# A change to a kernel

A Trainium2 kernel in raw Bass. Each change is traced through the code before it is run; then its result is given, and at the end why.

## The inputs

From the reference program:

~~~python
kernel_name = 'mk_flamingo_gated_d4_seqx_r8_3a62a4'
~~~

The reference program's inputs, by name, type and shape:

~~~text
x: float32 [16, 128, 256]
ctx_2048: float32 [16, 128, 256]
mask_Bx1xSxS_fk0: float32 [16, 1, 128, 128]
mask_BxS2_ik0: int32 [16, 128]
g_xattn: float32 [4]
g_ffn: float32 [4]
L0_xattn_Wq: float32 [128, 128]
L0_xattn_bq: float32 [128]
L0_xattn_Wk: float32 [32, 128]
L0_xattn_bk: float32 [32]
L0_xattn_Wv: float32 [32, 128]
L0_xattn_bv: float32 [32]
L0_xattn_Wo: float32 [128, 128]
L0_xattn_bo: float32 [128]
L0_ffn_gate_w: float32 [8, 256]
L0_ffn_expert_fc1: float32 [8, 176, 256]
L0_ffn_expert_fc2: float32 [8, 176, 256]
L0_ffn_expert_proj: float32 [8, 256, 176]
L0_ffn_shared_fc1: float32 [704, 256]
L0_ffn_shared_fc2: float32 [704, 256]
L0_ffn_shared_proj: float32 [256, 704]
L0_ffn_shared_gate_w: float32 [1, 256]
L1_xattn_Wq: float32 [256, 256]
L1_xattn_Wk: float32 [256, 256]
L1_xattn_Wv: float32 [256, 256]
L1_xattn_Wo: float32 [256, 256]
L1_xattn_gate: float32 [1, 32, 1, 1]
L1_ffn_gate_up_proj: float32 [4, 256, 512]
L1_ffn_down_proj: float32 [4, 256, 256]
L2_xattn_Wq: float32 [256, 256]
L2_xattn_bq: float32 [256]
L2_xattn_Wk: float32 [256, 256]
L2_xattn_bk: float32 [256]
L2_xattn_Wv: float32 [256, 256]
L2_xattn_bv: float32 [256]
L2_xattn_Wo: float32 [256, 256]
L2_xattn_bo: float32 [256]
L2_xattn_ln_gamma: float32 [256]
L2_xattn_ln_beta: float32 [256]
L2_xattn_residual_scale: float32 []
L2_ffn_w_gate: float32 [832, 256]
L2_ffn_w_up: float32 [832, 256]
L2_ffn_w_down: float32 [256, 832]
L3_xattn_Wq: float32 [256, 2048]
L3_xattn_Wk: float32 [256, 512]
L3_xattn_Wv: float32 [256, 512]
L3_xattn_Wo: float32 [2048, 256]
L3_xattn_q_norm_w: float32 [128]
L3_xattn_k_norm_w: float32 [128]
L3_ffn_gate_w: float32 [64, 256]
L3_ffn_gate_up_proj: float32 [64, 256, 192]
L3_ffn_down_proj: float32 [64, 96, 256]
L3_ffn_shared_gate_w: float32 [192, 256]
L3_ffn_shared_up_w: float32 [192, 256]
L3_ffn_shared_down_w: float32 [256, 192]
~~~

## The kernel

This version passes the check below. Parts that the changes do not touch are left out, as marked.

~~~python
# ... lines 1 to 4 stand in the diff
F32 = mybir.dt.float32
BF16 = mybir.dt.bfloat16
U32 = mybir.dt.uint32
I32 = mybir.dt.int32
ALU = mybir.AluOpType
ACT = mybir.ActivationFunctionType
AXX = mybir.AxisListType.X
P = 128
NB = 16
S = 128
D = 256
KD = D // P
BANK = 512
BLK = 4
NBLK = NB // BLK
PAIR = 2
# ... lines 21 to 26 left out
TERMS = ((0, 3, 0), (1, 2, 3), (2, 1, 5))
# ... lines 28 to 33 left out
H2, HD2 = 16, 16
# ... lines 35 to 41 left out
DX = D + 24
# ... lines 43 to 45 left out
COLS = 52800
A_AT, B_AT, WORK_AT = 8800, 22900, 34300
# ... lines 48 to 50 left out
    def up(self, by=1):
        self.total += by
        return self.sem, by
    def now(self):
        return self.sem, self.total
    def at(self, n):
        return self.sem, self.base + n
class Arena:
    def __init__(self, tensor, lo, hi):
        self.tensor, self.at, self.hi = tensor, lo, hi
    def f32(self, cols, rows=P):
        a = self.at
        self.at += cols
        if self.at > self.hi:
            raise RuntimeError(f"arena full: {self.at} > {self.hi}")
        return self.tensor[0:rows, a:a + cols]
    def bf16(self, cols, rows=P):
        return self.f32(-(-cols // 2), rows).bitcast(BF16)[:, 0:cols]
def split_cols(ap, k):
    return ap.rearrange("p (k n) -> p k n", k=k)
def chunks_of(src, k=KD):
# ... lines 72 to 75 left out
        self.sbuf = nc.alloc_sbuf_tensor("sbuf", [P, COLS], F32).ap()
# ... lines 77 to 80 left out
        self.X = [self.x_all[:, b * D:(b + 1) * D] for b in range(NB)]
# ... lines 82 to 87 left out
    def mark(self, name):
        if name not in self.marks:
            self.marks[name] = Mark(self.nc, name)
        mark = self.marks[name]
        mark.base = mark.total
        return mark
    def bank(self, i, n=1):
        return self.psum[:, i * BANK:(i + n) * BANK]
    def dram(self, name, shape, dtype):
        return self.nc.dram_tensor(name, shape, dtype, kind="Internal").ap()
def setup(m):
    nc, A = m.nc, m.A
    pe, dve, act, pool, sp = nc.tensor, nc.vector, nc.scalar, nc.gpsimd, nc.sync
# ... lines 101 to 105 left out
    m.chain = m.mark("dve_chain")
# ... lines 107 to 124 left out
def ln_stats(m, src, n, var_ready, ring=None):
    ring = ring or m.stats
    dve, chain, s = m.nc.vector, m.chain, ring[n % len(ring)]
# ... lines 128 to 132 left out
def ln_root(m, n, var_ready, rstd_ready, ring=None):
    ring = ring or m.stats
    pool, s = m.nc.gpsimd, ring[n % len(ring)]
    pool.wait_ge(*var_ready.at(n + 1))
    pool.tensor_tensor(s[:, 8:9], s[:, 8:9], m.half_neg, ALU.pow).then_inc(*rstd_ready.up())
def ln_apply(m, src, dst, n, rstd_ready, ring=None):
    ring = ring or m.stats
    dve, s = m.nc.vector, ring[n % len(ring)]
    dve.wait_ge(*rstd_ready.at(n + 1))
    return dve.tensor_scalar(dst, src, s[:, 6:7], s[:, 8:9], ALU.subtract, ALU.mult)
# ... lines 143 to 145 left out
        mem = self.mem = Arena(m.sbuf, B_AT, COLS)
        self.wo, self.bo = mem.f32(P), mem.f32(2)
        early = self.early = Arena(m.sbuf, COLS - 5508, COLS)
# ... lines 149 to 159 left out
        for dst, name in ((self.wk[:, 0:32], "l0_wkT"), (self.wk[:, 32:64], "l0_wkpT"), (self.cosk, "l0_cosk"), (self.sink, "l0_sink"), (self.bk, "l0_bk2"), (self.wv, "l0_wvT")):
# ... lines 161 to 163 left out
        A, sp = self.m.A, self.m.nc.sync
        for dst, name in ((self.wq, "l0_wqT"), (self.wqp, "l0_wqpT"), (self.cosq, "l0_cosq"), (self.sinq, "l0_sinq"), (self.bq, "l0_bq2")):
# ... lines 166 to 168 left out
        for dst, name in ((self.bo[:, 0:1], "l0_bo"), (self.wo, "l0_woT")):
# ... lines 170 to 172 left out
    pe, dve, act, pool, sp = nc.tensor, nc.vector, nc.scalar, nc.gpsimd, nc.sync
    w = m.l0a_weights
    mem, ctx_t, ctx_in = w.mem, w.ctx, w.ctx_in
# ... lines 176 to 178 left out
    early = w.early
# ... lines 180 to 183 left out
    v_t = [mem.f32(2 * G0 * 32) for _ in range(5)]
# ... lines 185 to 209 left out
    cleared, stacks_cleared = m.mark("cleared_by_dve"), m.mark("cleared_by_pool")
    var_ready, rstd_ready, xn_ready = m.mark("var_ready"), m.mark("rstd_ready"), m.mark("xn_ready")
    ctx_turned, ctx_kept = m.mark("ctx_turned"), m.mark("ctx_kept")
    q_made, q_read, q_roped = m.mark("q_projected"), m.mark("q_bank_read"), m.mark("q_roped")
    k_made, k_read, k_roped = m.mark("k_projected"), m.mark("k_bank_read"), m.mark("k_roped")
    v_made, v_ready = m.mark("v_projected"), m.mark("v_ready")
    q_hi, q_rest, q_mid, q_lo = (m.mark(f"q_{s}") for s in ("hi", "rest", "mid", "lo"))
    k_hi, k_rest, k_mid, k_lo = (m.mark(f"k_{s}") for s in ("hi", "rest", "mid", "lo"))
    scored, maxed, shifted, exped = (m.mark(s) for s in ("scored", "maxed", "diff_turned", "exped"))
    top_split, top_turned, top_kept = m.mark("sums_ready"), m.mark("sums_turned"), m.mark("xt_kept")
    valued, av_kept, av_turned, av_read = m.mark("valued"), m.mark("av_scaled"), m.mark("av_summed"), m.mark("av_read")
    out_turned, out_kept, projected, proj_read = m.mark("xn_turned"), m.mark("normed"), m.mark("projected"), m.mark("proj_read")
    x_done = m.x_l0a = m.mark("x_after_l0_attention")
# ... lines 223 to 244 left out
    def pe_queries(b):
        if b >= 3:
            pe.wait_ge(*ctx_kept.at(b + 1))
        pe.wait_ge(*xn_ready.at(b + 1))
        pe.matmul(q_bank(b)[:, 0:T0], wq, xn_t[b % 3], start=True, stop=True)
        pe.matmul(q_bank(b)[:, T0:2 * T0], wqp, xn_t[b % 3], start=True, stop=True).then_inc(*q_made.up())
    def pe_keys(b):
        if b >= 3:
            pe.wait_ge(*top_kept.at(b - 1))
        else:
            pe.wait_ge(*ctx_kept.at(b + 1))
        pe.matmul(k_bank(b)[0:32, 0:T0], wk[:, 0:32], ctx_t[b % 3], start=True, stop=True)
        pe.matmul(k_bank(b)[0:32, T0:2 * T0], wk[:, 32:64], ctx_t[b % 3], start=True, stop=True).then_inc(*k_made.up())
# ... lines 258 to 387 left out
        last = NB - 1
# ... lines 389 to 409 left out
    def dve_norm_stats(b):
        dve.wait_ge(*(m.x_in[b // BLK].at(16) if b else m.x_first_in))
        ln_stats(m, m.X[b], b, var_ready)
    def dve_norm(b):
        if b >= 3:
            dve.wait_ge(*q_made.at(b - 2))
        ln_apply(m, m.X[b], xn_t[b % 3], b, rstd_ready).then_inc(*xn_ready.up())
    def dve_rope_queries(b):
        q_a, q_b, _, _ = rope_room(b)
# ... lines 419 to 426 left out
        _, _, k_a, k_b = rope_room(b)
# ... lines 428 to 449 left out
        top, chain = top_t[b % 2], m.chain
# ... lines 451 to 577 left out
    def act_exp(u):
        b = u // 8
        act.wait_ge(*shifted.at(u + 1))
        if u >= 12:
            act.wait_ge(*valued.at(2 * ((u - 12) // 8) + 2))
        act.activation(e_t[u % 12], shift_bank[u % 2], ACT.Exp).then_inc(*exped.up())
# ... lines 584 to 650 left out
        q_a, q_b, _, _ = rope_room(b)
# ... lines 652 to 657 left out
        _, _, k_a, k_b = rope_room(b)
# ... lines 659 to 700 left out
        dst = dram[b].rearrange("(c d) (h t) -> c d h t", c=6, h=heads)[blocks].rearrange("n d h t -> (d h) n t")
# ... lines 702 to 711 left out
    def sp_load_stacks(b):
        if b >= 3:
            sp.wait_ge(*shifted.at(8 * (b - 3) + 8))
        sp.wait_ge(*q_out[b % 2].at(48 * (b // 2 + 1)))
        sp.dma_start(q_stack[b % 3][STACK:STACK + 48], q_dram[b]).then_inc(*q_in[b % 3].up(16))
        sp.wait_ge(*k_out[b % 2].at(48 * (b // 2 + 1)))
        sp.dma_start(k_stack[b % 3][STACK:STACK + 48], k_dram[b]).then_inc(*k_in[b % 3].up(16))
# ... lines 719 to 749 left out
        self.m, mem = m, Arena(m.sbuf, A_AT, B_AT)
# ... lines 751 to 754 left out
        self.loaded = m.mark("l0f_weights_loaded")
    def load_piece(self, i):
        A, sp, loaded = self.m.A, self.m.nc.sync, self.loaded
# ... lines 758 to 770 left out
def l0_ffn(m, ahead, room, wide):
    nc, A = m.nc, m.A
    pe, dve, act, pool, sp = nc.tensor, nc.vector, nc.scalar, nc.gpsimd, nc.sync
# ... lines 774 to 776 left out
    xn = ahead.f32(BLK * D)
# ... lines 778 to 781 left out
    th_t = [wide.f32(BANK) for _ in range(3)]
    h_t = [wide.f32(BANK) for _ in range(3)]
    sel_in, sel_ready = m.mark("l3_router_loaded"), m.mark("small_weights_ready")
    cleared = m.mark("slots_cleared")
    var_ready, rstd_ready, xn_ready = m.mark("f_var"), m.mark("f_rstd"), m.mark("xq_ready")
    xn_turned, xt_kept = m.mark("xq_turned"), m.mark("xq_kept")
# ... lines 788 to 790 left out
    x_done = m.x_l0f = m.mark("x_after_l0_ffn")
    upped, selected, projected = m.mark("f_upped"), m.mark("hq_ready"), m.mark("f_downed")
    tanhed, silued, up_read, gated = m.mark("f_tanhed"), m.mark("f_g_read"), m.mark("f_u_read"), m.mark("h_rounded")
    NV = NBLK * NF0
    acc = m.bank(6, 2)
    up_bank = [m.bank(2, 2), m.bank(4, 2)]
# ... lines 797 to 799 left out
        r, at, got = small[blk % 2], 0, {}
# ... lines 801 to 831 left out
        blk, f = divmod(v, NF0)
# ... lines 833 to 842 left out
        blk, f = divmod(v, NF0)
# ... lines 844 to 848 left out
    def pe_down(v):
        blk, f = divmod(v, NF0)
        M = rows[f]
# ... lines 852 to 879 left out
    def dve_norm_stats(blk):
        dve.wait_ge(*m.x_l0a.at(BLK * (blk + 1)))
        for i in range(BLK):
            ln_stats(m, m.X[blk * BLK + i], blk * BLK + i, var_ready)
    def dve_norm(blk):
        if blk:
            dve.wait_ge(*xn_turned.at(2 * blk))
        for i in range(BLK):
            n = blk * BLK + i
            ln_apply(m, m.X[n], xn[:, i * D:(i + 1) * D], n, rstd_ready).then_inc(*xn_ready.up())
    def dve_router_logits(blk):
        c, chain = cuts(blk), m.chain
# ... lines 892 to 898 left out
        c, chain = cuts(blk), m.chain
# ... lines 900 to 912 left out
        dve.tensor_copy(c["index"], c["idx"]).then_inc(*chain.up())
    def dve_router_combine(blk):
        c, chain = cuts(blk), m.chain
# ... lines 916 to 918 left out
        for k, dst in enumerate((c["comb"][:, :, 0:8], c["tmp"][:, :, 0:8])):
# ... lines 920 to 929 left out
        c, chain = cuts(blk), m.chain
# ... lines 931 to 948 left out
        M, h, th, up = rows[f], h_t[v % 3], th_t[v % 3], up_bank[v % 2]
# ... lines 950 to 958 left out
    def dve_add(blk):
        xs = m.x_all[:, blk * BLK * D:(blk + 1) * BLK * D]
        dve.wait_ge(*projected.at(NF0 * (blk + 1)))
        dve.scalar_tensor_tensor(xs, acc, m.gates[:, 4:5], xs, ALU.mult, ALU.add).then_inc(*x_done.up())
# ... lines 963 to 991 left out
    def act_keep_x(blk, k):
        act.wait_ge(*xn_turned.at(2 * blk + k + 1))
        if blk >= 2:
            act.wait_ge(*upped.at(NF0 * (blk - 1)))
        act.activation(xt_t[blk % 2][:, k], pro_bank, ACT.Copy).then_inc(*xt_kept.up())
# ... lines 997 to 1001 left out
    def act_tanh(v):
        M = rows[v % NF0]
# ... lines 1004 to 1016 left out
    def pool_roots(blk):
        for n in range(blk * BLK, blk * BLK + BLK):
            ln_root(m, n, var_ready, rstd_ready)
    def pool_program():
        for blk in range(1, NBLK):
# ... lines 1022 to 1037 left out
    stage.pe_turn_x, stage.pe_router, stage.pe_turn_combine, stage.pe_up, stage.pe_select = pe_turn_x, pe_router, pe_turn_combine, pe_up, pe_select
    stage.dve_clear, stage.dve_norm_stats, stage.dve_norm, stage.dve_select_weights = dve_clear, dve_norm_stats, dve_norm, dve_select_weights
    stage.dve_router_logits, stage.dve_router_top, stage.dve_router_combine = dve_router_logits, dve_router_top, dve_router_combine
    stage.dve_router_split, stage.dve_keep_combine, stage.dve_gate = dve_router_split, dve_keep_combine, dve_gate
    stage.act_keep_x, stage.act_router, stage.act_tanh = act_keep_x, act_router, act_tanh
    stage.pool_roots, stage.sp_load_iota, stage.sp_load_select = pool_roots, sp_load_iota, sp_load_select
# ... lines 1044 to 1046 left out
        self.m, mem = m, Arena(m.sbuf, B_AT, WORK_AT)
        self.wq, self.wk, self.wv = (split_cols(mem.f32(KD * D), KD) for _ in range(3))
        self.wo = split_cols(mem.f32(KD * D), KD)
        self.gu = mem.f32(E1 * KD * 2 * D).rearrange("p (e k n) -> p e k n", e=E1, k=KD)
# ... lines 1051 to 1054 left out
        self.loaded = m.mark("l1_weights_loaded")
    def load(self):
        A, sp, loaded = self.m.A, self.m.nc.sync, self.loaded
        for dst, name in ((self.wq, "l1_wq"), (self.wk, "l1_wk"), (self.wv, "l1_wv"), (self.wo, "l1_wo")):
            sp.dma_start(dst, chunks_of(A[name])).then_inc(*loaded.up(16))
        for dst, name in ((self.cos, "l1_cos"), (self.sin, "l1_sin"), (self.cosq, "l1_cosq"), (self.sinq, "l1_sinq")):
# ... lines 1061 to 1065 left out
def l1_attention(m):
    nc, A = m.nc, m.A
    pe, dve, act, pool, sp = nc.tensor, nc.vector, nc.scalar, nc.gpsimd, nc.sync
# ... lines 1069 to 1086 left out
    VW = 16
# ... lines 1088 to 1153 left out
    def pe_queries(pair):
        pe_take_pro(q_read, pair + 1)
        pe.wait_ge(*xt_kept.at(pair + 1))
        pe_project(w.wq, xt_t[pair % 2], q_made)
    def pe_keys(pair):
        pe_take_pro(k_read, pair + 1)
        pe_project(w.wk, xt_t[pair % 2], k_made)
# ... lines 1161 to 1276 left out
    def dve_norm_stats(pair):
        for i in range(PAIR):
            n = PAIR * pair + i
            ln_stats(m, m.X[n], n, var_ready)
    def dve_norm(pair):
        if pair:
            dve.wait_ge(*xn_turned.at(pair))
        for i in range(PAIR):
            n = PAIR * pair + i
            ln_apply(m, m.X[n], xn[:, i * D:(i + 1) * D], n, rstd_ready).then_inc(*xn_ready.up())
# ... lines 1287 to 1356 left out
    def dve_add(b):
        dve.wait_ge(*projected.at(b + 1))
        dve.scalar_tensor_tensor(m.X[b], pro_bank[:, 0:D], m.gates[:, 1:2], m.X[b], ALU.mult, ALU.add).then_inc(*x_done.up())
# ... lines 1360 to 1405 left out
    def act_keep_x(pair):
        act.wait_ge(*xn_turned.at(pair + 1))
        if pair >= 2:
            act.wait_ge(*v_made.at(2 * pair - 2))
        act.activation(xt_t[pair % 2], split_cols(pro_bank, KD), ACT.Copy).then_inc(*xt_kept.up())
# ... lines 1411 to 1415 left out
    def act_hi(n):
        pair, i = divmod(n, 3)
        act.wait_ge(*(a_kept.at(pair + 1), q_roped.at(2 * pair + 2), k_roped.at(2 * pair + 2))[i])
        if n >= 2:
            act.wait_ge(*parts_out[n % 2].at(64 * (n // 2)))
        act.activation(split_cols(part_t[n % 2], 3)[:, 0], val, ACT.Copy).then_inc(*p_hi.up())
    def act_mid(n):
        act.wait_ge(*p_rest.at(n + 1))
        act.activation(split_cols(part_t[n % 2], 3)[:, 1], tmp, ACT.Copy).then_inc(*p_mid.up())
# ... lines 1425 to 1435 left out
    def act_exp(i):
        if i >= 4:
            act.wait_ge(*valued.at(i // 2 - 1))
        for h in range(2):
            act.wait_ge(*turned.at(2 * i + h + 1))
            act.activation(e_t[i % 4][:, h * BANK:(h + 1) * BANK], turn_bank[:, h * BANK:(h + 1) * BANK], ACT.Exp).then_inc(*exped.up())
# ... lines 1442 to 1476 left out
    def pool_rest(n):
        pool.wait_ge(*p_hi.at(n + 1))
        pool.tensor_tensor(tmp, val, split_cols(part_t[n % 2], 3)[:, 0], ALU.subtract).then_inc(*p_rest.up())
    def pool_lo(n):
        pool.wait_ge(*p_mid.at(n + 1))
        pool.tensor_tensor(split_cols(part_t[n % 2], 3)[:, 2], tmp, split_cols(part_t[n % 2], 3)[:, 1], ALU.subtract).then_inc(*p_lo.up())
# ... lines 1483 to 1493 left out
    def pool_roots(pair):
        for i in range(PAIR):
            ln_root(m, PAIR * pair + i, var_ready, rstd_ready)
# ... lines 1497 to 1533 left out
    def sp_load_stack(b, kind):
# ... lines 1535 to 1543 left out
        for part, cnt, at in TERMS:
            dst = stack_raw[kind][b % ring].bitcast(BF16)[HD1 * at:HD1 * (at + cnt)]
            if kind == "q":
                src = parts_dram[kind][b, part].rearrange("(d h) t -> d (h t)", d=HD1).unsqueeze(0).broadcast_to([cnt, HD1, H1 * S])
            else:
                src = parts_dram[kind][b, 0:cnt].rearrange("i (d h) t -> i d (h t)", d=HD1)
# ... lines 1550 to 1554 left out
    def sp_program():
# ... lines 1556 to 1563 left out
        for p in range(-1, NPAIR):
# ... lines 1565 to 1586 left out
            if p + 2 < NPAIR:
                sp_store_parts(p + 2, "k")
    sp_program()
    dve_program()
# ... lines 1591 to 1597 stand in the diff
    HALF = NB * S // E1 // 2
    HB = NB // 2
    NUP = 2 * E1 * KD
    mem = Arena(m.sbuf, WORK_AT, COLS)
    xn_t = [mem.f32(BLK * D) for _ in range(2)]
    xT = mem.f32(KD * NB * S).rearrange("p (k e n) -> p k e n", k=KD, e=E1)
# ... lines 1604 to 1618 stand in the diff
    def pe_turn_x(blk):
        if blk < 2:
            pe.wait_ge(*xn_ready.at(BLK * (blk + 1)))
        else:
            pe.wait_ge(*late_ready.at(BLK * (blk - 1)))
        if blk:
            pe.wait_ge(*xt_kept.at(blk))
        for i in range(BLK):
            for k in range(KD):
                last = pe.transpose(turn_bank[:, (k * BLK + i) * P:(k * BLK + i + 1) * P], xn_t[blk % 2][:, i * D + k * P:i * D + (k + 1) * P], m.ident)
        last.then_inc(*xn_turned.up())
    def pe_up(g):
# ... lines 1631 to 1641 stand in the diff
        e = d % E1
        pe.wait_ge(*gated.at(2 * d + 2))
        if d >= 2:
            pe.wait_ge(*y_kept.at(d - 1))
        for c in range(KD):
            for k in range(KD):
                last = pe.matmul(down_bank[d % 2][:, c * HALF:(c + 1) * HALF], w.down[:, e, k, c * P:(c + 1) * P], h_t[d % 2][:, k], start=(k == 0), stop=(k == KD - 1))
# ... lines 1649 to 1656 stand in the diff
        last.then_inc(*y_turned.up())
    def pe_program():
        pe_turn_x(0)
        pe_turn_x(1)
        for g in range(NUP + 2):
# ... lines 1662 to 1664 left out
                pe_down((g - 3) // 2)
            if g == 5:
# ... lines 1667 to 1677 stand in the diff
            dve.wait_ge(*late_ready.at(n - len(m.stats) - HB + 1))
        ln_stats(m, m.X[n], n, var_ready)
    def dve_norm_apply(n):
        blk, i = divmod(n, BLK)
        ln_apply(m, m.X[n], xn_t[blk][:, i * D:(i + 1) * D], n, rstd_ready).then_inc(*xn_ready.up())
# ... lines 1683 to 1689 stand in the diff
        if d >= 2:
            dve.wait_ge(*downed.at(d - 1))
        dve.scalar_tensor_tensor(h_t[d % 2][:, c], th, 0.5, up[:, HALF:2 * HALF], ALU.mult, ALU.mult).then_inc(*gated.up())
    def dve_add(blk):
        xs = m.x_all[:, blk * BLK * D:(blk + 1) * BLK * D]
        dve.wait_ge(*y_turned.at(blk + 1))
        dve.scalar_tensor_tensor(xs, y_bank[blk], m.gates[:, 5:6], xs, ALU.mult, ALU.add).then_inc(*x_done.up())
    def dve_program():
# ... lines 1698 to 1704 left out
        for n in range(HB + 1, HB + BLK):
            dve_norm_stats(n)
        for g in range(NUP):
# ... lines 1708 to 1717 stand in the diff
        act.wait_ge(*xn_turned.at(blk + 1))
        dst = xT[:, :, :, blk * P:(blk + 1) * P].rearrange("p k e n -> p k n e")
        act.activation(dst, turn_bank.rearrange("p (k n e) -> p k n e", k=KD, e=E1), ACT.Copy).then_inc(*xt_kept.up())
    def act_tanh(g):
# ... lines 1722 to 1728 stand in the diff
        dst = yT[:, :, half * NB * S // 2:(half + 1) * NB * S // 2].rearrange("p k (n e) -> p k n e", e=E1)[:, :, :, e]
        act.activation(dst, split_cols(down_bank[d % 2], KD), ACT.Copy).then_inc(*y_kept.up())
    def act_program():
        act_keep_x(0)
        act_keep_x(1)
        for g in range(NUP + 2):
# ... lines 1735 to 1737 left out
                act_keep_y((g - 3) // 2)
            if g == 5:
# ... lines 1740 to 1745 stand in the diff
        if i == 0:
            pool.wait_ge(*xn_turned.at(blk - 1))
        pool.wait_ge(*rstd_ready.at(n + 1))
        pool.tensor_scalar(xn_t[blk % 2][:, i * D:(i + 1) * D], m.X[n], st[:, 6:7], st[:, 8:9], ALU.subtract, ALU.mult).then_inc(*late_ready.up())
    def pool_program():
        pool.wait_ge(*m.x_l1a.at(NB))
        for n in range(NB):
# ... lines 1753 to 1761 stand in the diff
    act_program()
    pool_program()
class L2Weights:
# ... lines 1765 to 1778 left out
    def load(self):
        A, sp, loaded = self.m.A, self.m.nc.sync, self.loaded
# ... lines 1781 to 1792 left out
class L3Weights:
# ... lines 1794 to 1801 left out
    def load_piece(self, i):
        A, sp, loaded = self.m.A, self.m.nc.sync, self.loaded
        if i < 2:
            sp.dma_start(self.wq[:, i], chunks_of(A["l3_wq"])[:, i]).then_inc(*loaded.up(16))
        elif i == 2:
            sp.dma_start(self.wk, chunks_of(A["l3_wk"])).then_inc(*loaded.up(16))
            sp.dma_start(self.wv, chunks_of(A["l3_wv"])).then_inc(*loaded.up(16))
            sp.dma_start(self.w[:, 0:2], A["l3_qkw"]).then_inc(*loaded.up(16))
# ... lines 1810 to 1832 stand in the diff
    s_t = [mem.f32(16) for _ in range(3)]
    th_t, h_t = ([raw.f32(F2) for _ in range(2)] for _ in range(2))
    ht_t = [raw.bf16(NF2 * P) for _ in range(2)]
    parts_dram = {n: m.dram(f"l2_{n}_parts", [NB, 3, D, S], BF16) for n in "kq"}
# ... lines 1837 to 1843 stand in the diff
    p_hi, p_rest, p_mid, p_lo = (m.mark(f"q_{s}") for s in ("hi", "rest", "mid", "lo"))
    v_made, v_ready = m.mark("v_projected"), m.mark("v_ready")
    scored, exped, clipped, valued = m.mark("scored"), m.mark("exped"), m.mark("maxed"), m.mark("valued")
    av_read, normed, projected, y_scaled = m.mark("av_read"), m.mark("normed"), m.mark("projected"), m.mark("proj_read")
# ... lines 1848 to 1851 left out
    f_scales, upped, tanhed, g_read, u_read = m.mark("f_scales"), m.mark("f_upped"), m.mark("f_tanhed"), m.mark("f_g_read"), m.mark("f_u_read")
    h_round, out_scale, hq_turned, ht_kept, downed = m.mark("h_rounded"), m.mark("hq_ready"), m.mark("diff_turned"), m.mark("ht_kept"), m.mark("f_downed")
    x_mid = m.mark("x_after_l2_attention")
    x_done = m.x_l2 = m.mark("x_after_l2_ffn")
# ... lines 1856 to 1859 left out
    KINDS = "kq"
    def halves(a):
        return split_cols(a, 2)[:, :, 0:HF2]
# ... lines 1863 to 1868 stand in the diff
            pe.wait_ge(*v_ready.at(2 * pair - 1))
        src = m.ctxT[:, :, pair * N:(pair + 1) * N]
# ... lines 1871 to 1874 left out
    def pe_turn_x(pair):
        pe.wait_ge(*k_read.at(pair + 1))
        pe.wait_ge(*xn_ready.at(PAIR * (pair + 1)))
# ... lines 1878 to 1881 left out
    def pe_queries(pair):
# ... lines 1883 to 1901 left out
    def pe_scores(u):
# ... lines 1903 to 1965 left out
    def pe_down(f):
        pe.wait_ge(*ht_kept.at(2 * f + 2))
        for i in range(NF2):
            M = min(P, F2 - i * P)
            last = pe.matmul(down_bank[:, 0:D], ht_t[f % 2][0:M, i * P:(i + 1) * P], w.q[2][0:M, i, :], start=(i == 0), stop=(i == NF2 - 1))
        last.then_inc(*downed.up())
    def pe_add_sums():
# ... lines 1973 to 1990 stand in the diff
                pe_project_out(y)
            if paired and i % 2 == 0:
                pe_queries(i // 2 + 1)
# ... lines 1994 to 2011 left out
            if i + 1 < NB:
                pe_scores(2 * i + 2)
# ... lines 2014 to 2029 stand in the diff
        dve.wait_ge(*chain.now())
        for n in range(3):
            flat = w.raw[n] if n < 2 else w.raw[n][:, 0:NF2 - 1]
            dve.tensor_reduce(wsum[:, n:n + 1], flat.rearrange("p k n -> p (k n)"), AXX, ALU.add, apply_absolute_value=True).then_inc(*chain.up())
        dve.tensor_reduce(wsum[0:F2 % P, 3:4], w.raw[2][0:F2 % P, NF2 - 1], AXX, ALU.add, apply_absolute_value=True).then_inc(*chain.up())
# ... lines 2035 to 2048 left out
    def dve_ternary(n, part, rows):
        src, dst = part(w.raw[n]), part(w.q[n])
        chain = m.chain
        dve.tensor_scalar(src, src, wscale[0:rows, 4 + n:5 + n], ROUND, ALU.mult, ALU.add).then_inc(*chain.up())
        dve.wait_ge(*chain.now())
        dve.tensor_scalar(src, src, ROUND, -1.0, ALU.subtract, ALU.max).then_inc(*chain.up())
        dve.wait_ge(*chain.now())
        dve.tensor_scalar(dst, src, 1.0, None, ALU.min).then_inc(*weights_ready.up())
    def dve_norm_stats(pair):
# ... lines 2058 to 2063 stand in the diff
    def dve_normalise(u):
        b, s = divmod(u, 2)
# ... lines 2066 to 2071 left out
        dve.reciprocal(R, T.rearrange("p (n r) -> p n r", r=32)[:, :, HD2]).then_inc(*m.chain.up())
        dve.wait_ge(*m.chain.now())
        dve.tensor_tensor(packed.rearrange("p (c j r) -> p j c r", j=2, r=HD2), T3[:, :, :, 0:HD2],
                          R.rearrange("p (j c) -> p j c", j=2).unsqueeze(3).broadcast_to([P, 2, 4, HD2]), ALU.mult).then_inc(*m.chain.up())
# ... lines 2076 to 2112 left out
    def dve_ffn_gate(f):
        th, h, chain = th_t[f % 2], h_t[f % 2], m.chain
# ... lines 2115 to 2134 left out
    def dve_ffn_add(f):
        dve.wait_ge(*out_scale.at(f + 1))
# ... lines 2137 to 2147 stand in the diff
            f, y = i - 3, i - 2
            if f >= 0:
# ... lines 2150 to 2175 left out
    def act_scale_weights():
        act.wait_ge(*w.loaded.now())
# ... lines 2178 to 2184 stand in the diff
        made, bias, scale, bank_read = ((k_made, w.bk, 1.0, k_read), (q_made, w.bq, 0.25, q_read))[i]
        val = val_t[j % 2][:, 0:KD * N]
        act.wait_ge(*made.at(pair + 1))
        if j == 1:
            act.wait_ge(*scaled.at(3))
# ... lines 2190 to 2197 left out
    def act_keep_x(pair):
        act.wait_ge(*xn_turned.at(pair + 1))
        if pair >= 2:
            act.wait_ge(*q_made.at(pair - 1))
        act.activation(xt_t[pair % 2], split_cols(pro_bank, KD), ACT.Copy).then_inc(*xt_kept.up())
    def act_hi(j):
        act.wait_ge(*(k_read, q_read)[j % 2].at(j // 2 + 1))
        if j >= 2:
            act.wait_ge(*parts_out[j % 2].at(64 * (j // 2)))
        act.activation(split_cols(part_t[j % 2], 3)[:, 0], val_t[j % 2][:, 0:KD * N], ACT.Copy).then_inc(*p_hi.up())
    def act_mid(j):
        act.wait_ge(*p_rest.at(j + 1))
        act.activation(split_cols(part_t[j % 2], 3)[:, 1], val_t[j % 2][:, KD * N:], ACT.Copy).then_inc(*p_mid.up())
# ... lines 2211 to 2215 left out
    def act_exp(u):
        b = u // 2
        act.wait_ge(*scored.at(u + 1))
        if u >= 4:
            act.wait_ge(*valued.at(u - 3))
        act.activation(d_t[u % 4], score_bank, ACT.Exp, bias=w.attb[:, b:b + 1], scale=w.att[:, b:b + 1]).then_inc(*exped.up())
# ... lines 2222 to 2226 left out
    def act_keep_xq(f):
        act.wait_ge(*xq_turned.at(f + 1))
        if f >= 2:
            act.wait_ge(*upped.at(2 * (f - 1)))
        act.activation(xq_t[f % 2], split_cols(xq_bank[:, 0:D], KD), ACT.Identity, bias=minus_round).then_inc(*xq_kept.up())
    def act_tanh(f):
        act.wait_ge(*upped.at(2 * f + 1))
        act.wait_ge(*f_scales.at(2 * f + 1))
        act.activation(split_cols(th_t[f % 2], 2), halves(g_bank), ACT.Tanh, scale=s_t[f % 3][:, 4:5]).then_inc(*tanhed.up())
    def act_keep_hq(f):
        full = (NF2 - 1) * P
        act.wait_ge(*hq_turned.at(f + 1))
        if f >= 2:
            act.wait_ge(*downed.at(f - 1))
# ... lines 2241 to 2265 stand in the diff
                act_bias(j)
                act_hi(j)
# ... lines 2268 to 2285 left out
    def pool_norm(pair):
        if pair:
            pool.wait_ge(*xn_turned.at(pair))
        for i in range(PAIR):
            n = PAIR * pair + i
# ... lines 2291 to 2296 stand in the diff
    def pool_rest(j):
        val, tmp = val_t[j % 2][:, 0:KD * N], val_t[j % 2][:, KD * N:]
        pool.wait_ge(*p_hi.at(j + 1))
        pool.tensor_tensor(tmp, val, split_cols(part_t[j % 2], 3)[:, 0], ALU.subtract).then_inc(*p_rest.up())
    def pool_lo(j):
        pool.wait_ge(*p_mid.at(j + 1))
        pool.tensor_tensor(split_cols(part_t[j % 2], 3)[:, 2], val_t[j % 2][:, KD * N:], split_cols(part_t[j % 2], 3)[:, 1], ALU.subtract).then_inc(*p_lo.up())
# ... lines 2304 to 2313 left out
    def pool_out_scale(f):
        def c(i):
            return s_t[f % 3][:, i:i + 1]
        pool.wait_ge(*h_round.at(f + 1))
# ... lines 2318 to 2336 stand in the diff
                pool_delta_root(y)
            if j < 2 * NPAIR:
                pool_rest(j)
            if f >= 0:
                pool_out_scale(f)
            if 0 <= y < NB:
                ln_root(m, y, f_var, f_rstd, ffn_stats)
            if j < 2 * NPAIR:
                pool_lo(j)
# ... lines 2346 to 2353 stand in the diff
    def sp_store_parts(j):
        pair, i = divmod(j, 2)
        p5 = part_t[j % 2].rearrange("p (i c b n) -> p i c b n", i=3, c=KD, b=PAIR)
        sp.wait_ge(*p_lo.at(j + 1))
        for t in range(PAIR):
# ... lines 2359 to 2391 stand in the diff
    act_program()
    pool_program()
# ... lines 2394 to 2404 left out
def l3_attention(m):
# ... lines 2406 to 2408 left out
    N = N2
    mem, low = Arena(m.sbuf, WORK_AT, COLS), Arena(m.sbuf, A_AT, B_AT)
    pick = mem.f32(32 * G3)
    xn = mem.f32(PAIR * D)
# ... lines 2413 to 2417 left out
    kT_t, v_t = ([low.f32(BANK) for _ in range(3)] for _ in range(2))
# ... lines 2419 to 2426 left out
    before_f, before, ones, zeros = mem.f32(P), mem.bf16(P), mem.bf16(P), mem.f32(DX)
# ... lines 2428 to 2434 left out
    pro_stats, route_stats = m.stats[0:4], m.stats[4:6]
    router_in, set_ready = m.mark("l3_router_loaded"), m.mark("l2_set")
    var_ready, rstd_ready, xn_ready = m.mark("var_ready"), m.mark("rstd_ready"), m.mark("xn_ready")
    xn_turned, xt_kept = m.mark("xn_turned"), m.mark("xt_kept")
# ... lines 2439 to 2441 left out
    k_turned, k_ready, v_made, v_ready = m.mark("k_roped"), m.mark("k_ready"), m.mark("v_projected"), m.mark("v_ready")
    scored, maxed, exped, normed = m.mark("scored"), m.mark("maxed"), m.mark("exped"), m.mark("normed")
    turned, e_kept, valued, o_kept = m.mark("diff_turned"), m.mark("e_kept"), m.mark("valued"), m.mark("av_read")
    projected = m.mark("projected")
    r_var, r_rstd, xr_ready, xr_turned, xrT_kept = (m.mark(n) for n in ("f_var", "f_rstd", "xq_ready", "xq_turned", "xq_kept"))
    logits_made, logits_max, logits_exp, sel_ready, ranked, rank_read = (m.mark(f"r_{s}") for s in ("logits", "shifted", "exp", "sel", "ranked", "rank_read"))
    x_done = m.x_l3a = m.mark("x_after_l3_attention")
# ... lines 2449 to 2498 left out
    def pe_keys(b):
        pe_take_misc(k_read, b + 1)
        for k in range(KD):
            last = pe.matmul(misc, m.ctxT[:, k, b * S:(b + 1) * S], w.wk[:, k, :], start=(k == 0), stop=(k == KD - 1))
        last.then_inc(*k_made.up())
# ... lines 2504 to 2626 left out
    def dve_norm_stats(pair):
        for i in range(PAIR):
            n = PAIR * pair + i
            ln_stats(m, m.X[n], n, var_ready, pro_stats)
    def dve_norm(pair):
        if pair:
            dve.wait_ge(*xn_turned.at(pair))
        for i in range(PAIR):
            n = PAIR * pair + i
            ln_apply(m, m.X[n], xn[:, i * D:(i + 1) * D], n, rstd_ready, pro_stats).then_inc(*xn_ready.up())
# ... lines 2637 to 2691 left out
    def dve_add(b):
        dve.wait_ge(*projected.at(b + 1))
        dve.scalar_tensor_tensor(m.X[b], out_bank[:, 0:D], m.gates[:, 3:4], m.X[b], ALU.mult, ALU.add).then_inc(*x_done.up())
# ... lines 2695 to 2791 left out
    def act_keep_x(pair):
        act.wait_ge(*xn_turned.at(pair + 1))
        if pair >= 2:
            act.wait_ge(*q_made.at(G3 * (pair - 1)))
        act.activation(xt_t[pair % 2], split_cols(misc, KD), ACT.Copy).then_inc(*xt_kept.up())
# ... lines 2797 to 3133 left out
    def act_keep_x(n):
        act.wait_ge(*turned.at(n + 1))
        if n >= 2:
            act.wait_ge(*upped.at(n - 1))
        act.activation(xeT_t[n % 2], x_bank[n % 2][:, 0:D], ACT.Copy).then_inc(*x_kept.up())
# ... lines 3139 to 3241 left out
def program(nc, A, out):
# ... lines 3243 to 3248 left out
    m.l1_weights = L1Weights(m)
    m.l2_weights = L2Weights(m)
# ... lines 3251 to 3257 stand in the diff
def constants():
    c = {"ident": np.eye(P, dtype=np.float32)}
# ... lines 3260 to 3264 left out
    scale = np.float32(1.0 / np.sqrt(HD0))
# ... lines 3266 to 3285 left out
def layout(i):
    a = {n: i[n] for n in ("x", "ctx_2048", "g_xattn", "g_ffn")}
    half = [(d + HD0 // 2) % HD0 for d in range(HD0)]
# ... lines 3289 to 3348 left out
~~~

## The check

Each version is built for the chip and then run in the instruction-level simulator with its race detector on. The run must end, and the outputs must be finite and agree with the reference within bounds. A version can fail by a data race, a semaphore race, a deadlock, NaN or inf, wrong values, a read of memory that it has not written, or a refusal by the build. The simulator fills memory that was never written with NaN and refuses most reads of bytes that still belong to an earlier tile.

## Change 1, to the kernel above

~~~diff
--- before.py
+++ after.py
@@ -1,4 +1,4 @@
-from contextlib import ExitStack
+from collections import namedtuple
 import numpy as np
 import concourse.bass as bass
 from concourse import mybir
@@ -1591,7 +1591,7 @@
     pe_program()
     act_program()
     pool_program()
-def l1_ffn(m):
+def l1_ffn(m, ahead):
     nc, A = m.nc, m.A
     pe, dve, act, pool, sp = nc.tensor, nc.vector, nc.scalar, nc.gpsimd, nc.sync
     w = m.l1_weights
@@ -1604,15 +1604,15 @@
     yT = split_cols(mem.f32(KD * NB * S), KD)
     th_t = [mem.f32(HALF) for _ in range(3)]
     h_t = [split_cols(mem.f32(KD * HALF), KD) for _ in range(2)]
-    var_ready, rstd_ready, xn_ready = m.mark("var_ready"), m.mark("rstd_ready"), m.mark("xn_ready")
-    late_ready, xn_turned, xt_kept = m.mark("y_affine"), m.mark("xn_turned"), m.mark("xt_kept")
-    upped, tanhed, silued, gated = m.mark("scored"), m.mark("exped"), m.mark("maxed"), m.mark("normed")
-    downed, y_kept, y_turned = m.mark("projected"), m.mark("ctx_kept"), m.mark("ctx_turned")
+    var_ready, rstd_ready, xn_ready = m.mark("a_maxed"), m.mark("l1_gate_ready"), m.mark("av_scaled")
+    late_ready, xn_turned, xt_kept = m.mark("top_kept"), m.mark("a_scored"), m.mark("a_kept")
+    upped, tanhed, silued, gated = m.mark("a_projected"), m.mark("diff_by_act"), m.mark("av_summed"), m.mark("mask_ready")
+    downed, y_kept, y_turned = m.mark("vs_projected"), m.mark("ctx_kept"), m.mark("ctx_turned")
     x_done = m.x_l1f = m.mark("x_after_l1_ffn")
-    up_bank = [m.bank(i) for i in range(4)]
+    up_bank = [m.bank(i) for i in range(3)]
     down_bank = [m.bank(4), m.bank(5)]
     turn_bank = m.bank(6, 2)
-    y_bank = [turn_bank, turn_bank, m.bank(0, 2), m.bank(2, 2)]
+    y_bank = [turn_bank, turn_bank, m.bank(4, 2), turn_bank]
     def job(g):
         half, h = divmod(g, E1 * KD)
         return (half, *divmod(h, KD))
@@ -1631,11 +1631,11 @@
         half, e, c = job(g)
         if g == 0 or g == NUP // 2:
             pe.wait_ge(*xt_kept.at(2 * half + 2))
-        if g >= 4:
-            pe.wait_ge(*gated.at(g - 3))
+        if g >= 3:
+            pe.wait_ge(*gated.at(g - 2))
         for n in range(2):
             for k in range(KD):
-                last = pe.matmul(up_bank[g % 4][:, n * HALF:(n + 1) * HALF], w.gu[:, e, k, n * D + c * P:n * D + (c + 1) * P], xT[:, k, e, half * HALF:(half + 1) * HALF],
+                last = pe.matmul(up_bank[g % 3][:, n * HALF:(n + 1) * HALF], w.gu[:, e, k, n * D + c * P:n * D + (c + 1) * P], xT[:, k, e, half * HALF:(half + 1) * HALF],
                                  start=(k == 0), stop=(k == KD - 1))
         last.then_inc(*upped.up())
     def pe_down(d):
@@ -1649,8 +1649,8 @@
         last.then_inc(*downed.up())
     def pe_turn_y(blk):
         pe.wait_ge(*y_kept.at(E1 * (blk // 2 + 1)))
-        if blk == 1:
-            pe.wait_ge(*x_done.at(1))
+        if blk % 2:
+            pe.wait_ge(*x_done.at(blk // 2 + 1))
         for i in range(BLK):
             for k in range(KD):
                 last = pe.transpose(y_bank[blk][:, (i * KD + k) * P:(i * KD + k + 1) * P], yT[:, k, (blk * BLK + i) * P:(blk * BLK + i + 1) * P], m.ident)
@@ -1667,11 +1667,20 @@
                 pe_turn_x(2)
             if g == 7:
                 pe_turn_x(3)
+            if g == 9:
+                ahead.pe_keys(0)
+            if g == 10:
+                pe_turn_y(0)
             if g == 12:
-                pe_turn_y(0)
+                pe_turn_y(1)
+            if g == 13:
+                ahead.pe_turn_x(0)
             if g == 14:
-                pe_turn_y(1)
+                ahead.pe_queries(0)
+            if g == 16:
+                ahead.pe_keys(1)
         pe_turn_y(2)
+        ahead.pe_turn_x(1)
         pe_turn_y(3)
     def dve_norm_stats(n):
         if n >= HB + len(m.stats):
@@ -1683,7 +1692,7 @@
     def dve_gate(g):
         half, e, c = job(g)
         d = g // 2
-        th, up = th_t[g % 3], up_bank[g % 4]
+        th, up = th_t[g % 3], up_bank[g % 3]
         dve.wait_ge(*tanhed.at(g + 1))
         dve.scalar_tensor_tensor(th, th, 1.0, up[:, 0:HALF], ALU.add, ALU.mult).then_inc(*silued.up())
         dve.wait_ge(*silued.at(g + 1))
@@ -1708,10 +1717,18 @@
             if g < BLK:
                 dve_norm_stats(HB + BLK + g)
             dve_gate(g)
+            if g == 8:
+                ahead.dve_set()
+            if g == 10:
+                dve_add(0)
+            if g == 11:
+                ahead.dve_norm_stats(0)
+                ahead.dve_norm(0)
+            if g == 12:
+                dve_add(1)
             if g == 13:
-                dve_add(0)
-            if g == 15:
-                dve_add(1)
+                ahead.dve_norm_stats(1)
+                ahead.dve_norm(1)
         for blk in range(2, NBLK):
             dve_add(blk)
     def act_keep_x(blk):
@@ -1722,7 +1739,7 @@
         act.wait_ge(*upped.at(g + 1))
         if g >= 3:
             act.wait_ge(*gated.at(g - 2))
-        act.activation(th_t[g % 3], up_bank[g % 4][:, 0:HALF], ACT.Tanh, scale=0.5).then_inc(*tanhed.up())
+        act.activation(th_t[g % 3], up_bank[g % 3][:, 0:HALF], ACT.Tanh, scale=0.5).then_inc(*tanhed.up())
     def act_keep_y(d):
         half, e = divmod(d, E1)
         act.wait_ge(*downed.at(d + 1))
@@ -1740,6 +1757,25 @@
                 act_keep_x(2)
             if g == 7:
                 act_keep_x(3)
+            if g == 9:
+                ahead.act_scale_weights()
+            if g == 10:
+                ahead.act_bias(0)
+                ahead.act_hi(0)
+            if g == 11:
+                ahead.act_mid(0)
+            if g == 13:
+                ahead.act_keep_x(0)
+            if g == 14:
+                ahead.act_bias(1)
+                ahead.act_hi(1)
+            if g == 15:
+                ahead.act_mid(1)
+            if g == 17:
+                ahead.act_bias(2)
+                ahead.act_hi(2)
+        ahead.act_keep_x(1)
+        ahead.act_mid(2)
     def pool_norm(n):
         blk, i = divmod(n, BLK)
         st = m.stats[n % len(m.stats)]
@@ -1753,9 +1789,22 @@
             ln_root(m, n, var_ready, rstd_ready)
             if n >= HB:
                 pool_norm(n)
+        ahead.pool_rest(0)
+        ahead.pool_lo(0)
+        ahead.pool_roots(0)
+        ahead.pool_roots(1)
+        ahead.pool_rest(1)
+        ahead.pool_lo(1)
+        ahead.pool_rest(2)
+        ahead.pool_lo(2)
     def sp_program():
         sp.wait_ge(*m.x_l1a.at(NB))
         m.l2_weights.load()
+        ahead.sp_store_parts(0)
+        for b in range(PAIR):
+            ahead.sp_load_stack(b, "k")
+        ahead.sp_store_parts(1)
+        ahead.sp_load_stack(0, "q")
     sp_program()
     dve_program()
     pe_program()
@@ -1810,23 +1859,28 @@
         else:
             lo = 8 * (i - 3)
             sp.dma_start(self.wo[:, lo:lo + 8], chunks_of(A["l3_wo"], H3)[:, lo:lo + 8]).then_inc(*loaded.up(16))
+L2Ahead = namedtuple("L2Ahead", "pe_keys pe_turn_x pe_queries dve_set dve_norm_stats dve_norm act_scale_weights act_bias act_keep_x act_hi act_mid "
+                                "pool_roots pool_rest pool_lo sp_store_parts sp_load_stack")
 def layer_2(m):
     nc, A = m.nc, m.A
     pe, dve, act, pool, sp = nc.tensor, nc.vector, nc.scalar, nc.gpsimd, nc.sync
     w = m.l2_weights
     N = N2
-    mem, raw = Arena(m.sbuf, WORK_AT, COLS), Arena(m.sbuf, w.raw_at, w.raw_end)
-    xn = mem.f32(PAIR * D)
+    FREE_AT = 46340
+    mem, early, raw = Arena(m.sbuf, WORK_AT, FREE_AT), Arena(m.sbuf, FREE_AT, COLS), Arena(m.sbuf, w.raw_at, w.raw_end)
+    xn = early.f32(PAIR * D)
+    val_t = [early.f32(2 * KD * N) for _ in range(2)]
+    part_t = [early.bf16(3 * KD * N) for _ in range(2)]
+    ones, minus_round = early.f32(P), early.f32(1)
+    stack = {"k": [early.bf16(H2 * S) for _ in range(2)]}
     xt_t = [split_cols(mem.f32(KD * N), KD) for _ in range(2)]
-    val_t = [mem.f32(2 * KD * N) for _ in range(2)]
-    part_t = [mem.bf16(3 * KD * N) for _ in range(2)]
+    stack["q"] = [mem.bf16(H2 * S) for _ in range(2)]
     d_t = [mem.f32(8 * P) for _ in range(4)]
     turn_t = [mem.f32(D + P + 8) for _ in range(2)]
-    stack = {n: [mem.bf16(H2 * S) for _ in range(2)] for n in "kq"}
     v_t = [mem.f32(H2 * 32) for _ in range(4)]
     attn_t = [mem.f32(2 * P) for _ in range(2)]
     y_t = [mem.f32(16) for _ in range(2)]
-    ones, minus_round, row = mem.f32(P), mem.f32(1), mem.f32(D, 1)
+    row = mem.f32(D, 1)
     wsum, wscale = mem.f32(16), mem.f32(16)
     n_t = [mem.f32(D) for _ in range(2)]
     xq_t = [split_cols(mem.bf16(D), KD) for _ in range(2)]
@@ -1837,7 +1891,7 @@
     pro_stats, ffn_stats = m.stats[0:4], m.stats[4:6]
     parts_out = [m.mark(f"tile_stored_{i}") for i in range(2)]
     stack_in = {n: [m.mark(f"rows_loaded_{2 * k + i}") for i in range(2)] for k, n in enumerate("kq")}
-    cleared, set_ready, scaled, row_made, row_kept = m.mark("cleared_by_dve"), m.mark("l2_set"), m.mark("wo_cleared"), m.mark("k_ready"), m.mark("k_roped")
+    cleared, v_zero, set_ready, scaled, row_made, row_kept = m.mark("cleared_by_pool"), m.mark("q_roped"), m.mark("l2_set"), m.mark("wo_cleared"), m.mark("k_ready"), m.mark("k_roped")
     var_ready, rstd_ready, xn_ready = m.mark("var_ready"), m.mark("rstd_ready"), m.mark("xn_ready")
     xn_turned, xt_kept, beta_added = m.mark("xn_turned"), m.mark("xt_kept"), m.mark("y_affine")
     k_made, q_made, k_read, q_read = m.mark("k_projected"), m.mark("q_projected"), m.mark("k_bank_read"), m.mark("q_bank_read")
@@ -1863,6 +1917,8 @@
     def made_in(i):
         return 2 * (i // 2 + 1) + 1 if i % 2 == 0 else 2 * (i // 2 + 2)
     def pe_keys(pair):
+        if pair == 0:
+            pe.wait_ge(*w.loaded.now())
         if pair == 1:
             pe.wait_ge(*q_read.at(1))
         if pair >= 2:
@@ -1973,18 +2029,12 @@
         pe.wait_ge(*sums_ready.at(1))
         pe.matmul(sums_bank[:, 0:4], ones, wsum[:, 0:4], start=True, stop=True).then_inc(*sums_added.up())
     def pe_program():
+        pe_scores(0)
         pe.wait_ge(*m.x_l1f.at(NBLK))
-        pe.wait_ge(*w.loaded.now())
-        pe_keys(0)
-        pe_turn_x(0)
-        pe_queries(0)
-        pe_keys(1)
-        pe_turn_x(1)
         pe_values(0)
         pe_values(1)
         pe_bias_row()
         pe_add_sums()
-        pe_scores(0)
         for i in range(NB + 3):
             f, y, paired = i - 3, i - 2, made_in(i) < 2 * NPAIR
             if 0 <= y < NB:
@@ -2014,16 +2064,13 @@
             if 0 <= y < NB:
                 pe_up(y)
     def dve_set():
+        dve.wait_ge(*w.loaded.now())
         dve.tensor_scalar(w.rs, w.rs, 0.0, 0.3, ALU.max, ALU.min).then_inc(*set_ready.up())
         dve.tensor_scalar(w.att, w.mask, 0.5, None, ALU.is_gt).then_inc(*m.chain.up())
         dve.wait_ge(*m.chain.now())
         dve.tensor_scalar(w.attb, w.att, 1.0, 50.0, ALU.subtract, ALU.mult).then_inc(*set_ready.up())
         dve.memset(ones, 1.0).then_inc(*set_ready.up())
         dve.memset(minus_round, -ROUND).then_inc(*set_ready.up())
-        for a in v_t:
-            dve.memset(a, 0.0).then_inc(*m.chain.up())
-            dve.wait_ge(*m.chain.now())
-            dve.memset(split_cols(a, H2)[:, :, HD2:HD2 + 1], 1.0).then_inc(*cleared.up())
     def dve_sum_weights():
         chain = m.chain
         dve.memset(wsum, 0.0).then_inc(*chain.up())
@@ -2058,6 +2105,12 @@
         for i in range(PAIR):
             n = PAIR * pair + i
             ln_stats(m, m.X[n], n, var_ready, pro_stats)
+    def dve_norm(pair):
+        if pair:
+            dve.wait_ge(*xn_turned.at(pair))
+        for i in range(PAIR):
+            n = PAIR * pair + i
+            ln_apply(m, m.X[n], xn[:, i * D:(i + 1) * D], n, rstd_ready, pro_stats).then_inc(*xn_ready.up())
     def dve_clip(u):
         dve.wait_ge(*exped.at(u + 1))
         dve.tensor_scalar(d_t[u % 4], d_t[u % 4], EXP_HIGH, EXP_LOW, ALU.min, ALU.max).then_inc(*clipped.up())
@@ -2137,11 +2190,6 @@
         dve.wait_ge(*downed.at(f + 1))
         dve.scalar_tensor_tensor(m.X[f], down_bank[:, 0:D], s_t[f % 3][:, 10:11], m.X[f], ALU.mult, ALU.add).then_inc(*x_done.up())
     def dve_program():
-        dve.wait_ge(*m.x_l1f.at(NBLK))
-        dve_norm_stats(0)
-        dve_norm_stats(1)
-        dve.wait_ge(*w.loaded.now())
-        dve_set()
         dve_sum_weights()
         dve_weight_scales()
         for i in range(NB + 3):
@@ -2178,7 +2226,7 @@
         act.activation(w.gamma, w.gamma, ACT.Copy, scale=m.gates[:, 2:3]).then_inc(*scaled.up())
         act.activation(w.beta, w.beta, ACT.Copy, scale=m.gates[:, 2:3]).then_inc(*scaled.up())
         act.activation(w.bq, w.bq, ACT.Copy, scale=0.25).then_inc(*scaled.up())
-        act.wait_ge(*set_ready.at(1))
+        act.wait_ge(*set_ready.at(4))
         act.activation(w.wo, w.wo, ACT.Copy, scale=w.rs).then_inc(*scaled.up())
     def act_bias(j):
         pair, i = divmod(j, 2)
@@ -2241,25 +2289,11 @@
         act.activation(ht_t[f % 2][:, 0:full], hq_bank[:, 0:full], ACT.Identity, bias=minus_round).then_inc(*ht_kept.up())
         act.activation(ht_t[f % 2][0:F2 - full, full:], hq_bank[0:F2 - full, full:full + P], ACT.Identity, bias=minus_round[0:F2 - full]).then_inc(*ht_kept.up())
     def act_program():
-        act.wait_ge(*m.x_l1f.at(NBLK))
-        act_scale_weights()
-        act_bias(0)
-        act_keep_x(0)
-        act_hi(0)
-        act_bias(1)
-        act_hi(1)
-        act_mid(0)
-        act_bias(2)
-        act_keep_x(1)
-        act_mid(1)
-        act_hi(2)
-        act.wait_ge(*cleared.now())
+        act_exp(0)
+        act.wait_ge(*cleared.at(4))
         act_values(0)
         act_values(1)
         act_keep_row()
-        act_mid(2)
-        act.wait_ge(*set_ready.at(4))
-        act_exp(0)
         for i in range(NB + 3):
             f, y, j = i - 3, i - 2, made_in(i)
             if j < 2 * NPAIR:
@@ -2291,6 +2325,13 @@
             s = pro_stats[n % len(pro_stats)]
             pool.wait_ge(*rstd_ready.at(n + 1))
             pool.tensor_scalar(xn[:, i * D:(i + 1) * D], m.X[n], s[:, 6:7], s[:, 8:9], ALU.subtract, ALU.mult).then_inc(*xn_ready.up())
+    def pool_roots(pair):
+        for n in range(PAIR * pair, PAIR * pair + PAIR):
+            ln_root(m, n, var_ready, rstd_ready, pro_stats)
+    def pool_clear_values(a):
+        pool.memset(a, 0.0).then_inc(*v_zero.up())
+        pool.wait_ge(*v_zero.now())
+        pool.memset(split_cols(a, H2)[:, :, HD2:HD2 + 1], 1.0).then_inc(*cleared.up())
     def pool_add_beta(b):
         pool.wait_ge(*xn_ready.at(b + 1))
         pool.tensor_tensor(m.X[b], m.X[b], w.beta, ALU.add).then_inc(*beta_added.up())
@@ -2318,19 +2359,10 @@
         pool.tensor_tensor(c(10), c(7), wscale[:, 10:11], ALU.mult).then_inc(*out_scale.up())
     def pool_program():
         pool.wait_ge(*m.x_l1f.at(NBLK))
-        for n in range(4):
-            ln_root(m, n, var_ready, rstd_ready, pro_stats)
-        pool_norm(0)
-        pool_rest(0)
-        pool_norm(1)
-        pool_lo(0)
-        pool_rest(1)
-        pool_lo(1)
-        pool.wait_ge(*scaled.at(2))
-        for b in range(4):
+        for a in v_t:
+            pool_clear_values(a)
+        for b in range(2 * PAIR):
             pool_add_beta(b)
-        pool_rest(2)
-        pool_lo(2)
         for i in range(NB + 3):
             f, y, j, pair = i - 3, i - 2, made_in(i), i // 2 + 2
             if 0 <= y < NB:
@@ -2346,8 +2378,7 @@
             if 0 <= y < NB:
                 pool_scales(y)
             if i % 2 == 0 and pair < NPAIR:
-                for n in range(PAIR * pair, PAIR * pair + PAIR):
-                    ln_root(m, n, var_ready, rstd_ready, pro_stats)
+                pool_roots(pair)
                 pool_norm(pair)
                 for n in range(PAIR * pair, PAIR * pair + PAIR):
                     pool_add_beta(n)
@@ -2359,33 +2390,32 @@
             for c in range(KD):
                 dst = parts_dram[KINDS[i]][pair * PAIR + t, :, c * P:(c + 1) * P, :].rearrange("i r t -> r i t")
                 sp.dma_start(dst, p5[:, :, c, t, :]).then_inc(*parts_out[j % 2].up(16))
-    def sp_load_stacks(b):
+    def sp_load_stack(b, kind):
+        i, j = KINDS.index(kind), 2 * (b // PAIR) + KINDS.index(kind)
         if b >= 2:
             sp.wait_ge(*scored.at(2 * (b - 2) + 2))
-        for i, kind in enumerate(KINDS):
-            j = 2 * (b // PAIR) + i
-            sp.wait_ge(*parts_out[j % 2].at(64 * (j // 2 + 1)))
-            for part, cnt, at in TERMS:
-                dst = stack[kind][b % 2][HD2 * at:HD2 * (at + cnt)]
-                if kind == "q":
-                    src = parts_dram[kind][b, part].rearrange("(d h) t -> d (h t)", d=HD2).unsqueeze(0).broadcast_to([cnt, HD2, H2 * S])
-                else:
-                    src = parts_dram[kind][b, 0:cnt].rearrange("i (d h) t -> i d (h t)", d=HD2)
-                sp.dma_start(dst, src).then_inc(*stack_in[kind][b % 2].up(16))
+        sp.wait_ge(*parts_out[j % 2].at(64 * (j // 2 + 1)))
+        for part, cnt, at in TERMS:
+            dst = stack[kind][b % 2][HD2 * at:HD2 * (at + cnt)]
+            if kind == "q":
+                src = parts_dram[kind][b, part].rearrange("(d h) t -> d (h t)", d=HD2).unsqueeze(0).broadcast_to([cnt, HD2, H2 * S])
+            else:
+                src = parts_dram[kind][b, 0:cnt].rearrange("i (d h) t -> i d (h t)", d=HD2)
+            sp.dma_start(dst, src).then_inc(*stack_in[kind][b % 2].up(16))
     def sp_program():
         sp.wait_ge(*m.x_l1f.at(NBLK))
-        for j in range(2):
-            sp_store_parts(j)
-        for b in range(PAIR):
-            sp_load_stacks(b)
+        sp_load_stack(1, "q")
         sp_store_parts(2)
         for b in range(NB):
             if made_in(b) < 2 * NPAIR:
                 sp_store_parts(made_in(b))
             if b + 2 < NB:
-                sp_load_stacks(b + 2)
+                for kind in KINDS:
+                    sp_load_stack(b + 2, kind)
             if 2 <= b < 2 + m.l3_weights.PIECES:
                 m.l3_weights.load_piece(b - 2)
+    l1_ffn(m, L2Ahead(pe_keys, pe_turn_x, pe_queries, dve_set, dve_norm_stats, dve_norm, act_scale_weights, act_bias, act_keep_x, act_hi, act_mid,
+                      pool_roots, pool_rest, pool_lo, sp_store_parts, sp_load_stack))
     sp_program()
     dve_program()
     pe_program()
@@ -3251,7 +3281,6 @@
     m.l3_weights = L3Weights(m)
     l0_attention(m)
     l1_attention(m)
-    l1_ffn(m)
     layer_2(m)
     l3_attention(m)
     l3_experts(m)
~~~

### Trace

1. Hunks in order.
- Import: `ExitStack` out, `namedtuple` in.
- `l1_ffn` takes `ahead`; its marks are renamed; up banks go from four to three (0-2); `y_bank` becomes turn, turn, banks 4-5, turn.
- `pe_up` recycles modulo 3 with `gated.at(g - 2)`; `pe_turn_y` waits `x_done` for odd blocks.
- PE, DVE, ACT, Pool and SP programs of `l1_ffn` receive layer-2 prologue calls.
- `layer_2` splits its arena at `FREE_AT = 46340`, and v_t clearing moves to Pool with `v_zero`.
- `dve_set` gains the weight wait; `dve_norm` and `pool_roots` are new; ACT waits `set_ready.at(4)`; `scaled.at(2)` goes from Pool.
- `sp_load_stacks` is split by kind; `l1_ffn` is called inside `layer_2`.

2. Space. `l1_ffn`: xn_t 2048, xT 4096, yT 4096, th_t 768, h_t 1024, sum 12032, so it ends at 34300+12032 = 46332, eight columns below 46340. Early part: 512+2048+1536+129+2048 = 6273, ending at 52613, below 52800. The printed low part: xt_t 1024, stack q 2048, d_t 4096, turn_t 784, v_t 2048, attn_t 512, y_t 32, row 256, wsum/wscale 32, n_t 512, xq_t 256, s_t 48, ending at 45948. In bytes the margins of these two parts are 187×4 = 748 and 392×4 = 1568. It fits.

3. Low buffers used while `l1_ffn` runs. xt_t occupies 34300-35324, exactly xn_t[0]. `ahead.act_keep_x(0)` at ACT g=13 follows `act_keep_x(2)`, which waited for block 2's transposes, the last xn_t[0] readers. Stack q[0] at 35324-36348 is xn_t[1]; its DMA waits on parts of j=1, produced after ACT's `act_keep_x(3)`. Stack q[1] at 36348 lies in xT, but its load stays behind `x_l1f.at(NBLK)`. `act_exp(0)` writes d_t[0] at 37372-38396, also xT; it waits `scored.at(1)`, after every PE read of xT. The Trainium skill states that matmuls complete in program order, so this closes.

4. Later overlays. v_t at 42252-44300 lies in yT, and Pool clears it after `x_l1f`. wsum at 45100 lies in th_t[2], whose last use is DVE gate 14, and gate 15's own wait on `silued` covers that use before `dve_sum_weights`. Row is written by ACT only after `cleared.at(4)`, hence after `x_l1f`.

5. Up banks. g=3 writes bank 0 after `gated.at(1)`, meaning gate 0 has read it; g=8 writes bank 2 after gate 5; g=15 writes bank 0 after gate 12. `act_tanh` reads precede the gate. Closed.

6. Output banks. `pe_turn_y(0)` at g=10 writes 6-7; `pe_up(8)` already waited `xt_kept.at(4)`. Block 1 waits `x_done` 1. Block 2 overwrites 4-5 after `y_kept.at(8)`. Block 3 writes 6-7 after `x_done.at(2)`, when `dve_add(1)` has read. Eight transposes of 128 columns fill both banks exactly.

7. Where do the layer-2 projections go? Keys, turned x and queries wait on one another through `k_read`, `xt_kept` and `q_read`; bank 3 is the only one vacated. The bank definitions in layer 2 are left out. `pe_scores(0)` now precedes `x_l1f`; PE has waited `gated.at(16)` in `pe_down(7)`, so banks 0-2 are free. Were scores in 4-7 they would meet `dve_add(2)` or `dve_add(3)`; no printed line shows that.

8. Could the queues block? PE g=9 keys(0) → ACT g=10 bias/hi(0) → Pool rest(0) → ACT g=11 mid(0) → Pool lo(0), roots(0). DVE g=11 stats(0) feeds roots(0), then norm(0). PE g=13 turn_x(0) needs that and is followed by ACT keep_x(0). DVE g=13 issues stats(1), letting roots(1) run, and norm(1) needs only PE g=13. PE g=14 queries(0) → ACT bias/hi(1) → Pool rest(1) → ACT g=15 mid(1). PE g=16 keys(1) needs `q_read` 1 from ACT g=14.

9. The tail: ACT g=17 keeps y 7, then bias(2) and hi(2). hi(2) needs `parts_out[0]` at 64: SP stores part 0 with four DMAs, 4×16 = 64, depending only on `p_lo` 1. PE turn_y(2), turn_x(1), turn_y(3) then find `k_read` 2 and `x_done` 2. `pe_scores(0)` needs q[0], loaded before SP waits `x_l1f`. No cycle.

10. Names. Layer 2 marks first, so any shared name would let `l1_ffn` increments advance a layer-2 base+n wait. New names: a_maxed, l1_gate_ready, av_scaled, top_kept, a_scored, a_kept, a_projected, diff_by_act, av_summed, mask_ready, vs_projected; ctx_kept and ctx_turned stay. None appears among printed layer-2 marks; a few mark lines are left out. `w.loaded.now()` is emitted after SP's load, so it carries the full total.

11. Does the removed `scaled.at(2)` expose `w.beta`? `pool_rest(0)` waits `p_hi` 1. ACT issues `act_hi(0)` after scaling gamma and beta, and the Trainium skill describes ACT as strict FIFO. `pool_add_beta` comes later on Pool and also waits `xn_ready.at(b+1)` for the X reader. `act_exp(0)` finds attb through `set_ready.at(4)`, which counts exactly four increments.

12. Same-engine read of X: `dve_add(0)` at g=10, then gate 11 with its own `silued.at(12)` wait, then `ln_stats`. That wait covers the earlier DVE write. Stats slots 0-3 were last read by `pool_norm`; `late_ready` → turn_x(3) → xt_kept → upped 9 → gate 8 orders the reuse. `xn_ready` passes from DVE (1-4) to Pool (5 on) only after `xn_turned.at(2)`.

13. v_t clearing: zero, wait `v_zero.now()`, then the ones column; four `cleared` increments match `at(4)`. The tuple has 16 fields and receives 16 functions in the same order.

14. Forecast: no fault is met. The riskiest access is `pe_scores(0)` ahead of the `x_l1f` wait, covered for banks 0-2 by `pe.wait_ge(*gated.at(2 * d + 2))` in `pe_down(7)`. The residual risk is in the bank map and marks left out. A pass is expected.

Verdict before the run: it passes the check (chance of passing: 77 in 100).

### Result

The version passed the check. It also gave the right result on a Trainium2 chip.

## Why change 1 passed

A near version failed with a data race:

~~~text
RaceCondition: Single-core race (core 0)
WRITE(sbuf) without proper synchronization with prior op WRITE(sbuf) which is Pool instruction #347, but this WRITE is only synchronized with Pool instructions through #345.
Prior Instruction I-18488 :  PL Memset wait:S[x_after_l1_ffn]>=4 out=[dt.float32@sbuf_set+42252:[[52800, 128], [1, 512]]] mode=Const constant=0  update:S[q_roped]++1
Current Instruction I-18015 : ACT Activation wait:S[v_projected]>=17 out=[dt.float32@sbuf_set+42252:[[52800, 128], [32, 16], [1, 16]]] in=[dt.float32@psum_set+1536:[[4096, 128], [1, 256]], 0, 1, 0] func=ActivationFunctionType.Copy  update:S[v_ready]++1
~~~

From that version to this one:

~~~diff
--- before.py
+++ after.py
@@ -2291,5 +2291,5 @@
     def act_program():
         act_exp(0)
-        act.wait_ge(*cleared.now())
+        act.wait_ge(*cleared.at(4))
         act_values(0)
         act_values(1)
~~~

The clears of `v_t` moved from DVE to Pool, and ACT must not write those tiles before them. `act_program()` is called before `pool_program()`, so no `cleared` increment has been traced when ACT's wait is built. `now()` returns `self.total` at that moment, which is still the base. `at(4)` returns `self.base + 4`, naming the four future increments of `pool_clear_values`. That is the rule, and it comes from the code.

The near version used `cleared.now()`, so its wait asked for nothing new. PE's `pe_values` and Pool's first memset both start from `x_l1f.at(NBLK)`, which orders neither before the other. The message shows it: Pool Memset of 512 columns at 42252, which is `v_t[0]` (34300 + 7952), against the ACT Copy into the same tile, which waits only `v_projected` >= 17 and is synchronized with Pool through #345, not #347. With `at(4)` ACT starts its values after all four tiles are cleared and their ones columns are set. In the kernel before the change, `cleared.now()` was sound because `dve_set` made the increments and `dve_program()` was traced before `act_program()`.

The trace in hindsight. The forecast was right. Step 13 decided it: four `cleared` increments against `at(4)`, a count that holds, and step 4 used the same wait for `row`. Neither says that `now()` would have been void because Pool is traced after ACT. Step 7 left the layer-2 bank map open and step 10 left some mark names open; both rested on left-out lines. The pass settles that the early scores and the reused names raise no fault in the simulator, and the chip run gave the right result. Step 14 ranked `pe_scores(0)` as riskiest, while the near version broke at the values tiles.

To carry over. When a change moves the increments of a mark to another engine's program, check whether that program is traced before the waiter. `now()` counts only increments already traced, so a waiter traced earlier needs `at(n)` with the count of the increments it depends on.
